# A change to a kernel

A Trainium2 kernel in raw Bass. Each change is traced through the code before it is run; then its result is given, and at the end why.

## The inputs

The reference program's inputs, by name, type and shape:

~~~text
L0_attn_input_: float32 [4, 512, 256]
L0_attn_in_proj_w: float32 [2112, 256]
L0_attn_conv1d_weight: float32 [1536, 1, 4]
L0_attn_conv1d_bias: float32 [1536]
L0_attn_z_bias: float32 [512]
L0_attn_D: float32 [64]
L0_attn_out_proj_w: float32 [256, 512]
L0_ffn_Wg1: float32 [8, 256]
L0_ffn_Wg2: float32 [8, 8]
L0_ffn_Wup: float32 [8, 128, 256]
L0_ffn_bup: float32 [8, 128]
L0_ffn_Wdown: float32 [8, 256, 128]
L0_ffn_bdown: float32 [8, 256]
L0_c: float32 [4, 256]
L0_wmod: float32 [256, 1536]
~~~

## The kernel

This version passes the check below. Parts that the changes do not touch are left out, as marked.

~~~python
from contextlib import ExitStack
import concourse.bass as bass
from concourse import mybir
P = 128
BATCH, SEQ, DM = 4, 512, 256
DI, N_HEAD, HEAD, N_GRP, D_STATE = 512, 64, 8, 8, 64
KSIZE = 4
CHUNK = 64
N_EXP, D_EXP = 8, 128
TOK = BATCH * SEQ
N_TILE = TOK // P
TPB = SEQ // P
KD = DM // P
CT_ = DI // P
N_PROJ = 4 * CT_
N_CONV = 3 * CT_
N_IN = 4 * DI + N_HEAD
EPS = 1e-5
RANGE = 60.0
G_BANK = 2
FFN_KEPT = 3
LEVELS = 8
F32 = mybir.dt.float32
BF16 = mybir.dt.bfloat16
I32 = mybir.dt.int32
ALU = mybir.AluOpType
ACT = mybir.ActivationFunctionType
AX = mybir.AxisListType
C_ID, C_ONE, C_TRI, C_RANK = 0, P, 2 * P, 2 * P + CHUNK
C_ALL = C_RANK + N_EXP * N_EXP
E_MID, E_AB, E_BH, E_AL = 0, P, 2 * P, 3 * P
E_ALL = 4 * P
S_CB = N_CONV * KSIZE
S_ZB = S_CB + N_CONV
S_D = S_ZB + CT_
S_ALL = S_D + N_HEAD
MOD_TILES = ((0, 2 * KD), (2 * KD, 6 * KD))
def program_order():
    def proj(b, *tiles):
        return [("proj", b, m) for m in tiles]
    z_tiles = range(N_CONV, N_PROJ)
    steps = [("ln1", 0), ("mod", 0), ("ln1", 1), *proj(0, 0), ("ln1", 2), ("ln1", 3), ("dt", 0), ("dt", 1),
             ("abs", 0), ("abs", 1), *proj(0, 1), *proj(0, z_tiles[0]), ("exp", 0), ("exp", 1), *proj(0, 2),
             *proj(0, z_tiles[1]), ("mod", 1), ("log", 0), ("log", 1), *proj(0, 3), ("factors", 0),
             ("factors", 1), *proj(0, 4), ("decays",), ("flag",), *proj(0, 5), ("d_dt", 0), *proj(0, 6),
             ("diag", 0), *proj(0, 7), ("gates", 0), *proj(0, 8), *proj(0, 9), *proj(0, 10), *proj(0, 11),
             *proj(0, z_tiles[2]), *proj(0, z_tiles[3])]
    rest = []
    for slot in range(BATCH + 1):
        nxt = proj(slot + 1, *range(N_CONV)) if slot + 1 < BATCH else []
        fill = [nxt[:1], (proj(slot, *z_tiles) if 0 < slot < BATCH else []) + nxt[1:]]
        ffn = []
        if slot:
# ... lines 54 to 61 left out
        if slot == BATCH:
            steps.append(("z", slot - 1, TPB - 1))
            for kind in ("out", "norm"):
                steps += rest.pop(0) if rest else []
                steps.append((kind, slot - 1, TPB - 1))
            for group in rest + ffn:
                steps += group
            break
        gaps = 5 * TPB
        queue_a, queue_b = list(fill[1]), list(ffn)
        keep = FFN_KEPT if slot == BATCH - 1 else 0
        first = list(fill[0])
        turn = [0]
        def filler(early, hid_ok):
            out = []
            if early:
# ... lines 78 to 114 left out
    kind = step[0]
# ... lines 116 to 152 left out
    if kind in ("gate1", "gate2"):
# ... lines 154 to 163 left out
def adaln_block(nc, x_d, cT_d, wmod_d, win_d, small_d, wo_d, wg1_d, wg2_d,
                wup_d, bup_d, wdn_d, bdn_d, const_d, early_d, sel_d, gen_d, out_d):
    STEPS = program_order()
    tail_from = max(n for n, s in enumerate(STEPS) if s[0] in ("out", "norm"))
    bank_of, use_no, used = {}, {}, [0] * 8
    for n, step in enumerate(STEPS):
        for job, bank in bank_jobs(step, n > tail_from).items():
# ... lines 171 to 173 left out
    for n, step in enumerate(STEPS):
        for job, bank in bank_jobs(step, n > tail_from).items():
# ... lines 176 to 179 left out
    with ExitStack() as ctx:
        def sb(name, shape, dt=F32):
            return ctx.enter_context(nc.sbuf_tensor(name, shape, dt))
        def sem(name):
            return ctx.enter_context(nc.semaphore(name))
        ps = ctx.enter_context(nc.psum_tensor("ps", [P, 8, 512], F32))
        cst = sb("cst", [P, C_ALL])
        win = sb("win", [P, KD, N_IN])
        small = sb("small", [P, S_ALL])
        cw = small[:, 0:S_CB].rearrange("p (m t) -> p m t", t=KSIZE)
# ... lines 190 to 199 left out
        sel = sb("sel", [3 * N_EXP, N_EXP, P], BF16)
        identb = sb("identb", [P, P], BF16)
# ... lines 202 to 209 left out
        conv = sb("conv", [P, 2, N_CONV, SEQ])
        sz = sb("sz", [P, CT_, SEQ])
        dt = sb("dt", [P, N_TILE, N_HEAD])
        fu = sb("fu", [P, N_TILE, N_HEAD])
# ... lines 214 to 224 left out
        yT = sb("yT", [P, 2, CT_, P])
        st = sb("st", [P, 4, 4 * CHUNK])
        scr = sb("scr", [P, 2, KD * P])
        xn = sb("xn", [P, 4, DM])
# ... lines 229 to 233 left out
        rst = sb("rst", [P, 2, 1])
        hs = sb("hs", [P, N_EXP, SEQ])
        lg = sb("lg", [P, TPB, N_EXP])
        top = sb("top", [P, TPB, N_EXP])
# ... lines 238 to 242 left out
        tl = sb("tl", [P, TPB, N_EXP])
        sc = sb("sc", [P, TPB, N_EXP])
        s3 = sb("s3", [P, TPB, 3, N_EXP], BF16)
        sT = sb("sT", [N_EXP, SEQ])
        th = sT
        s3T = sb("s3T", [3 * N_EXP, SEQ], BF16)
        g_tab = sb("g_tab", [P, 3, P])
        g_fac = sb("g_fac", [P, 2, N_HEAD])
        g_xs = sb("g_xs", [P, DI])
        g_st = sb("g_st", [P, 4 * CHUNK])
        g_dec = sb("g_dec", [P, N_HEAD // 2])
        lent = conv[:, 1].rearrange("p m t -> p (m t)")
        xin = lent[:, 0:N_TILE * DM].rearrange("p (i d) -> p i d", i=N_TILE)
        base = N_TILE * DM
        sp_t, sp_l = (lent[:, base + 1024 * k:base + 1024 * (k + 1)] for k in range(2))
        sp_w = xtok[:, :, :].rearrange("p a c -> p (a c)")
        sp_m = ytok[:, :, :].rearrange("p a c -> p (a c)")
        early = yT[:, 0].rearrange("p m t -> p (m t)")
        sel32 = xv[0:3 * N_EXP, :, :].rearrange("p a c -> p (a c)")
        wmod = hs[:, :, :].rearrange("p e t -> p (e t)")[:, 0:KD * 6 * DM].rearrange("p (k n) -> p k n", k=KD)
        dt_f = dt[:, :, :].rearrange("p i h -> p (i h)")
        fu_f = fu[:, :, :].rearrange("p i h -> p (i h)")
        fv_f = fv[:, :, :].rearrange("p i h -> p (i h)")
        fq_f = fq[:, :, :].rearrange("p i h -> p (i h)")
        ident = cst[:, C_ID:C_ID + P]
        ld_x = [sem(f"ld_x{b}") for b in range(BATCH)]
        names = ["cst", "c", "wmod0", "wmod1", "win_x", "win_bc", "win_z", "win_dt", "early", "small", "wup", "ffn"]
        ld = {n: sem("ld_" + n) for n in names}
        ld_wo = sem("ld_wo")
        ld_wd = sem("ld_wd")
        ld_bd = sem("ld_bd")
        ld_res = [sem(f"ld_res{k}") for k in range(2)]
        full = [sem(f"bank{k}_full") for k in range(8)]
        consts_made = sem("consts_made")
        consts_cast = sem("consts_cast")
        csil_ready = sem("csil_ready")
        mod_ready = sem("mod_ready")
# ... lines 280 to 288 left out
        xn_ready = sem("xn_ready")
        xn_used = sem("xn_used")
        hT_ready = sem("hT_ready")
        abs_ready = sem("abs_ready")
        relu_ready = sem("relu_ready")
        expt_ready = sem("expt_ready")
        onep_ready = sem("onep_ready")
        ln_ready = sem("ln_ready")
        dt_ready = sem("dt_ready")
        inverse_ready = sem("inverse_ready")
        q_ready = sem("q_ready")
        eclip_ready = sem("eclip_ready")
        uv_ready = sem("uv_ready")
        dec_ready = sem("dec_ready")
        clip_counted = sem("clip_counted")
        flag_ready = sem("flag_ready")
        tap0 = sem("tap0_written")
        taps = sem("taps_added")
        silu_done = sem("silu_done")
        sz_ready = sem("silu_z_ready")
        xtok_ready = sem("xtok_ready")
        btok_ready = sem("btok_ready")
        gm_ready = sem("gm_ready")
        xv_ready = sem("xv_ready")
        xq_ready = sem("xq_ready")
        st_ready = sem("st_ready")
        yo_done = sem("yo_done")
        lg_ready = sem("lg_ready")
        ytok_ready = sem("ytok_ready")
        ysum_ready = sem("ysum_ready")
        yT_ready = sem("yT_ready")
        x1_ready = sem("x1_ready")
        wog_ready = sem("wog_ready")
        wdg_ready = sem("wdg_ready")
        hid_ready = sem("hid_ready")
        th_ready = sem("th_ready")
        dl_ready = sem("dl_ready")
        tl_ready = sem("tl_ready")
        sc_ready = sem("sc_ready")
        sT_ready = sem("sT_ready")
        h_ready = sem("h_ready")
        hs_ready = sem("hs_ready")
        x2_ready = sem("x2_ready")
        g_table = sem("general_table_loaded")
        g_pe = sem("general_tensor_steps")
        g_act = sem("general_scalar_steps")
        g_dve = sem("general_vector_steps")
        stored = [sem(f"stored{k}") for k in range(2)]
        def bank(job):
            return ps[:, bank_of[job], :]
        def wait_bank(eng, job):
            eng.wait_ge(full[bank_of[job]], use_no[job] + 1)
        def done(eng, kind, tiles):
            if tiles > 0:
                where = divmod(tiles - 1, TPB)
                wait_bank(eng, (kind, 1) + where if kind == "y" else (kind,) + where)
        def halves(h):
            return slice(512 * h, 512 * h + 512)
        def tile_no(b, i):
            return b * TPB + i
        def chunks_before(b, i):
            return b * (2 * TPB - 1) + 2 * i
        def releases():
            when = {("mod", 0): (mod_ready, 1), ("mod", 1): (mod_ready, 3), "flag": (flag_ready, 1)}
            for b in range(BATCH):
                for k in range(KD):
                    when["hT", b, k] = (hT_ready, KD * b + k + 1)
                    when["hid", b, k] = (hid_ready, KD * b + k + 1)
                for m in range(N_PROJ):
                    when["proj", b, m] = ((taps, 3 * (N_CONV * b + m + 1)) if m < N_CONV
                                          else (sz_ready, CT_ * b + m - N_CONV + 1))
                when["gate1", b] = (th_ready, b + 1)
                when["gate2", b] = (lg_ready, b + 1)
                when["sT", b] = (sT_ready, 2 * b + 1)
                when["s3", b] = (sT_ready, 2 * b + 2)
                for e in range(N_EXP):
                    when["up", b, e] = (h_ready, N_EXP * b + e + 1)
                    when["bc", b, e] = (hs_ready, N_EXP * b + e + 1)
                for i in range(TPB):
                    n = tile_no(b, i)
                    when["xt", b, i] = (xtok_ready, n + 1)
                    when["bt", b, i] = (btok_ready, n + 1)
                    when["z", b, i] = (yT_ready, n + 1)
                    when["out", b, i] = (x1_ready, n + 1)
                    when["down", b, i] = (x2_ready, n + 1)
                    for a in range(2):
                        when["cb", a, b, i] = (gm_ready, 2 * n + a + 1)
                        when["st", a, b, i] = (st_ready, chunks_before(b, i) + a + 1)
                        when["y", a, b, i] = (ytok_ready, 2 * n + a + 1)
            for b in range(BATCH + 1):
                when["gates", b] = (gates_ready, b + 1)
            for h in range(2):
                when["dt", h] = (relu_ready, h + 1)
                when["E", h] = (clip_counted, h + 1)
            for n in range(4):
                when["D", n] = (dec_ready, 2 * n + 2)
            return when
        when_read = releases()
        before = {}
        for job in bank_of:
            for other in bank_of:
                if bank_of[other] == bank_of[job] and use_no[other] == use_no[job] - 1:
                    before[job] = other
        def wait_bank_free(pe, job):
            if job in before:
                pe.wait_ge(*when_read[before[job]])
        G_PRE = {"pe": 1, "act": 0, "dve": 2}
        G_LEVEL = {"pe": 5, "act": 1, "dve": 7}
        G_FIRST = {"pe": 2, "act": 3, "dve": 2}
        G_OTHER = {"pe": 4, "act": 3, "dve": 7}
        def g_before(engine, n):
            rows, i = divmod(n, TPB)
            tiles_first = rows + (1 if i else 0)
            return (n * (G_PRE[engine] + LEVELS * G_LEVEL[engine]) + tiles_first * G_FIRST[engine]
                    + (n - tiles_first) * G_OTHER[engine])
# ... lines 404 to 461 left out
        def general_act(act, b, i):
# ... lines 463 to 465 left out
            with act.Fori(0, LEVELS) as lv:
# ... lines 467 to 470 left out
                act.activation(g_fac[:, :, :].rearrange("p w h -> p (w h)"), g_bank[:, 0:2 * N_HEAD], ACT.Exp,
                               scale=-1.0).then_inc(g_act, 1)
            p, d = p + LEVELS * G_LEVEL["pe"], d + LEVELS * G_LEVEL["dve"]
            act.wait_ge(g_dve, d)
            act.dma_start(g_tab[:, :, :], g_src[LEVELS]).then_inc(g_table, 16)
            act.wait_ge(g_pe, p + 1)
            act.activation(g_fac[:, :, :].rearrange("p w h -> p (w h)"), g_bank[:, 0:2 * N_HEAD], ACT.Exp,
                           scale=-1.0).then_inc(g_act, 1)
            for par in range(2):
                rows = slice(64 * par, 64 * par + 64)
                src = ps[rows, G_BANK, 2 * N_HEAD:3 * N_HEAD].rearrange("p (j a h) -> p a j h", a=2, h=8)[:, par]
                act.activation(g_dec[rows, :].rearrange("p (j h) -> p j h", h=8), src, ACT.Exp,
                               scale=-1.0).then_inc(g_act, 1)
            act.preload_act_table(ACT.Silu)
            act.wait_ge(g_dve, g_before("dve", n + 1))
        def general_dve(dve, b, i):
# ... lines 487 to 490 left out
            def scaled(w):
                return g_fac[:, w, :, None].to_broadcast([P, N_HEAD, HEAD])
            def add_y(par, count):
                yv = y.rearrange("p (j a h d) -> p a j h d", a=2, h=8, d=HEAD)[:, par]
                u = g_fac[:, 1, :].rearrange("p (j a h) -> p a j h", a=2, h=8)[:, par]
                part = scr[:, 0, :].rearrange("p (j h d) -> p j h d", h=8, d=HEAD)
                dve.tensor_tensor(part, g_bank[:, 0:256].rearrange("p (j h d) -> p j h d", h=8, d=HEAD),
                                  u[:, :, :, None].to_broadcast([P, CT_, 8, HEAD]), ALU.mult).then_inc(g_dve, 1)
                dve.wait_ge(g_dve, count + 1)
                y3 = y.rearrange("p (j a c) -> p a j c", a=2, c=64)[:, par]
                dve.tensor_tensor(y3, y3, scr[:, 0, :].rearrange("p (j c) -> p j c", c=64),
                                  ALU.add).then_inc(g_dve, 1)
            dve.wait_ge(ytok_ready, 2 * n + 2)
            dve.wait_ge(g_pe, p0 + 1)
# ... lines 505 to 527 left out
            if i:
# ... lines 529 to 535 left out
                dve.wait_ge(g_dve, d + 6)
                dve.tensor_tensor(g_st[:, :], g_st[:, :], g_bank[:, 0:256], ALU.add).then_inc(g_dve, 1)
            else:
                dve.wait_ge(g_pe, p + 2)
                dve.tensor_copy(g_st[:, :], g_bank[:, 0:256]).then_inc(g_dve, 1)
            dve.wait_ge(g_dve, g_before("dve", n + 1))
        def g_gm(n):
            return gm[:, n % 2].rearrange("p a c -> p (a c)")
# ... lines 544 to 546 left out
        def _(sp):
            xr = x_d.rearrange("b (i p) d -> b p i d", p=P)
            outr = out_d.rearrange("b (i p) d -> b p i d", p=P)
            wmod_r = wmod_d.rearrange("(k p) n -> p k n", p=P)
            win_r = win_d.rearrange("(k p) n -> p k n", p=P)
            def load_row(b):
                sp.dma_start(xin[:, b * TPB:(b + 1) * TPB, :], xr[b]).then_inc(ld_x[b], 16)
            def load_win(name, lo, hi):
                sp.dma_start(win[:, :, lo:hi], win_r[:, :, lo:hi]).then_inc(ld[name], 16)
            load_row(0)
            sp.dma_start(csb[:, :, :], cT_d.rearrange("(k p) b -> p k b", p=P)).then_inc(ld["c"], 16)
            sp.dma_start(cst[:, :], const_d).then_inc(ld["cst"], 16)
            sp.dma_start(wmod[:, :, 0:2 * DM], wmod_r[:, :, 0:2 * DM]).then_inc(ld["wmod0"], 16)
            sp.dma_start(small[:, :], small_d).then_inc(ld["small"], 16)
            load_row(1)
            load_win("win_x", 0, DI)
            load_row(2)
            load_row(3)
            load_win("win_dt", 4 * DI, N_IN)
            load_win("win_z", 3 * DI, 4 * DI)
            sp.dma_start(early, early_d).then_inc(ld["early"], 16)
            sp.dma_start(sel32, sel_d).then_inc(ld["early"], 16)
            sp.dma_start(wmod[:, :, 2 * DM:6 * DM], wmod_r[:, :, 2 * DM:6 * DM]).then_inc(ld["wmod1"], 16)
            load_win("win_bc", DI, 3 * DI)
            for t, d in ((wg1[:, :, :], wg1_d.rearrange("(k p) e -> p k e", p=P)), (wg2[:, :], wg2_d),
                         (bup[:, :], bup_d)):
                sp.dma_start(t, d).then_inc(ld["ffn"], 16)
            sp.dma_start(wup[:, :, :], wup_d.rearrange("(k p) n -> p k n", p=P)).then_inc(ld["wup"], 16)
            wo_r = wo_d.rearrange("(j p) n -> p j n", p=P)
            wd_r = wdn_d.rearrange("e p n -> p e n")
            for b in range(BATCH + 1):
                if b < BATCH:
                    if b >= 1:
                        done(sp, "out", TPB * b)
                    sp.dma_start(wog[:, :, :], wo_r).then_inc(ld_wo, 16)
                    if b >= 2:
                        sp.wait_ge(stored[b % 2], 16 * TPB * (b // 2))
                    sp.dma_start(x1[:, b % 2], xr[b]).then_inc(ld_res[b % 2], 16)
                    if b >= 1:
                        done(sp, "down", TPB * b)
                    sp.dma_start(wdg[:, :, :], wd_r).then_inc(ld_wd, 16)
                    sp.dma_start(bdg[:, :], bdn_d).then_inc(ld_bd, 16)
                if b >= 1:
                    for i in range(TPB):
                        sp.wait_ge(x2_ready, tile_no(b - 1, i) + 1)
                        sp.dma_start(outr[b - 1][:, i, :], x1[:, (b - 1) % 2, i, :]).then_inc(
                            stored[(b - 1) % 2], 16)
            for k in range(2):
                sp.wait_ge(stored[k], 16 * TPB * (BATCH // 2))
        @block.gpsimd
        def _(pool):
            chain = [0]
            def link(ins):
                chain[0] += 1
                ins.then_inc(pool_chain, 1)
                pool.wait_ge(pool_chain, chain[0])
            def rstd(n):
                pool.wait_ge(var_ready, n + 1)
                link(pool.tensor_scalar(rst[:, n % 2], mv[:, n % 2, 1:2], EPS, None, ALU.add))
                pool.tensor_tensor(rst[:, n % 2], rst[:, n % 2], half[:, 0:1], ALU.pow).then_inc(rstd_ready, 1)
            pool.memset(half[:, :], -0.5).then_inc(consts_made, 1)
            pool.wait_ge(consts_made, 1)
            for step in STEPS:
                kind = step[0]
                if kind == "ln1":
                    b = step[1]
                    r = rst1[:, b * TPB:(b + 1) * TPB, :]
                    pool.wait_ge(var_ready, TPB * (b + 1))
                    link(pool.tensor_scalar(r, mv1[:, b * TPB:(b + 1) * TPB, 1:2], EPS, None, ALU.add))
                    pool.tensor_tensor(r, r, half[:, 0:1, None].to_broadcast([P, TPB, 1]),
                                       ALU.pow).then_inc(rstd1_ready, 1)
                elif kind == "d_dt":
                    h = step[1]
                    fq_h = fq[:, 8 * h:8 * h + 8, :]
                    pool.wait_ge(ld["small"], 16)
                    pool.wait_ge(inverse_ready, h + 1)
                    pool.tensor_tensor(fq_h, fq_h, dh.rearrange("p (o h) -> p o h", o=1).to_broadcast([P, 8, N_HEAD]),
                                       ALU.mult).then_inc(q_ready, 1)
                elif kind == "mod" and step[1] == 1:
                    pool.wait_ge(mod_ready, 4)
                    for a, which in enumerate((2, 5)):
                        g = modT[:, which * KD:(which + 1) * KD, :]
                        sgn = gsg[:, a]
                        link(pool.tensor_scalar(sgn, g, 0.0, 2.0, ALU.is_ge, ALU.mult))
                        link(pool.tensor_scalar(sgn, sgn, 1.0, None, ALU.subtract))
                        link(pool.tensor_tensor(g, g, sgn, ALU.mult))
                        link(pool.tensor_scalar(g, g, 0.25, None, ALU.max))
                        pool.tensor_tensor(g, g, sgn, ALU.mult).then_inc(gates_made, 1)
                    pool.wait_ge(ld["cst"], 16)
                    pool.wait_ge(ld["early"], 32)
                    pool.tensor_copy(sel[:, :, :], sel32.rearrange(
                        "p (e c) -> p e c", e=N_EXP)).then_inc(consts_cast, 1)
                    pool.tensor_copy(identb[:, :], ident).then_inc(consts_cast, 1)
                elif kind == "tr":
                    b, i = step[1:]
                    n = tile_no(b, i)
                    r = n % 2
                    pool.wait_ge(uv_ready, 4)
                    pool.wait_ge(q_ready, n // 8 + 1)
                    pool.wait_ge(xtok_ready, n + 1)
                    if n == 0:
                        pool.wait_ge(consts_cast, 1)
                    if n >= 2:
                        done(pool, "y", n - 1)
                    xh = xtok[:, r].rearrange("p (h d) -> p h d", d=HEAD)
                    pool.tensor_tensor(xv[:, r].rearrange("p (h d) -> p h d", d=HEAD), xh,
                                       fv[:, n, :, None].to_broadcast([P, N_HEAD, HEAD]),
                                       ALU.mult).then_inc(xv_ready, 1)
                    pool.wait_ge(xv_ready, n + 1)
                    pool.tensor_tensor(xh, xh, fq[:, n, :, None].to_broadcast([P, N_HEAD, HEAD]),
                                       ALU.mult).then_inc(xq_ready, 1)
                elif kind == "norm":
                    rstd(N_TILE + tile_no(*step[1:]))
                elif kind == "fold_out":
                    b = step[1]
                    pool.wait_ge(gates_ready, b + 1)
                    pool.wait_ge(ld_wo, 16 * (b + 1))
                    pool.tensor_tensor(wog[:, :, :], wog[:, :, :], gates[:, 0:1, :].to_broadcast([P, CT_, DM]),
                                       ALU.mult).then_inc(wog_ready, 1)
                elif kind == "fold_down":
                    b = step[1]
                    pool.wait_ge(ld_wd, 16 * (b + 1))
                    pool.wait_ge(ld_bd, 16 * (b + 1))
                    pool.wait_ge(gates_ready, b + 2)
                    pool.tensor_tensor(wdg[:, :, :], wdg[:, :, :],
                                       gates[:, 1:2, :].to_broadcast([P, N_EXP, DM]),
                                       ALU.mult).then_inc(wdg_ready, 1)
                    pool.tensor_tensor(bdg[:, :], bdg[:, :], gates[0:N_EXP, 1, :],
                                       ALU.mult).then_inc(wdg_ready, 1)
        @block.scalar
        def _(act):
            pending = []
            hold_silu = False
            def silu_conv():
                b, m = pending.pop(0)
                act.wait_ge(taps, 3 * (N_CONV * b + m + 1))
                dst = conv[:, b % 2, m, :]
                act.activation(dst, dst, ACT.Silu).then_inc(silu_done, 1)
            out_of_range = [None]
            act.wait_ge(ld["c"], 16)
            act.activation(csil[:, :, :], csb[:, :, :], ACT.Silu).then_inc(csil_ready, 1)
            for step in STEPS:
                kind = step[0]
                if kind == "ln1":
                    b = step[1]
                    act.wait_ge(mod_ready, 2)
                    for k in range(KD):
                        wait_bank(act, ("hT", b, k))
                        act.activation(hT[:, k, b * SEQ:(b + 1) * SEQ], bank(("hT", b, k)), ACT.Identity,
                                       bias=modT[:, k, b:b + 1],
                                       scale=modT[:, KD + k, b:b + 1]).then_inc(hT_ready, 1)
                elif kind == "abs":
                    h = step[1]
                    wait_bank(act, ("dt", h))
                    act.activation(sp_t[:, halves(h)], bank(("dt", h)), ACT.Abs).then_inc(abs_ready, 1)
                elif kind == "exp":
                    h = step[1]
                    hold_silu = True
                    act.wait_ge(abs_ready, h + 1)
                    act.activation(sp_t[:, halves(h)], sp_t[:, halves(h)], ACT.Exp,
                                   scale=-1.0).then_inc(expt_ready, 1)
                    if h == 1:
                        for h in range(2):
                            act.wait_ge(onep_ready, h + 1)
                            act.activation(sp_l[:, halves(h)], sp_w[:, halves(h)], ACT.Ln).then_inc(ln_ready, 1)
                elif kind == "factors":
                    h = step[1]
                    s = halves(h)
                    act.wait_ge(eclip_ready, h + 1)
                    act.activation(fu_f[:, s], sp_l[:, s], ACT.Exp, scale=-1.0).then_inc(uv_ready, 1)
                    act.activation(fv_f[:, s], sp_l[:, s], ACT.Exp).then_inc(uv_ready, 1)
                elif kind == "flag":
# ... lines 719 to 721 left out
                elif kind == "decays":
                    for n in range(4):
                        which, h = n // 2, n % 2
                        wait_bank(act, ("D", n))
                        cnt = 8 if n < 3 else 7
                        for par in range(2):
                            rows = slice(64 * par, 64 * par + 64)
                            src = ps[rows, bank_of[("D", n)], 0:cnt * N_HEAD].rearrange(
                                "p (i j a h) -> p i j a h", j=CT_, a=2, h=8)[:, :, :, par, :]
                            dst = dec[rows, 8 * h:8 * h + cnt, which, :].rearrange("p i (j h) -> p i j h", h=8)
                            ins = act.activation(dst, src, ACT.Exp, scale=-1.0)
                            ins.then_inc(dec_ready, 1)
                elif kind == "proj":
                    b, m = step[1:]
                    wait_bank(act, step)
                    if (b, m) == (0, N_CONV):
                        act.wait_ge(ld["small"], 16)
                    if m == 0:
                        if b >= 2:
                            done(act, "y", TPB * (b - 1))
                        if b == 1:
                            act.wait_ge(xn_ready, N_TILE)
                            act.wait_ge(clip_counted, 2)
                            act.wait_ge(uv_ready, 4)
                            act.wait_ge(consts_cast, 2)
                            act.wait_ge(dec_ready, 8)
                    if m < N_CONV:
                        act.activation(conv[:, b % 2, m, :], bank(step), ACT.Identity, bias=cb[:, m:m + 1],
                                       scale=cw[:, m, KSIZE - 1:KSIZE]).then_inc(tap0, 1)
                    else:
                        if m == N_CONV and b:
                            act.wait_ge(yT_ready, TPB * b)
                        act.activation(sz[:, m - N_CONV, :], bank(step), ACT.Silu,
                                       bias=zb[:, m - N_CONV:m - N_CONV + 1]).then_inc(sz_ready, 1)
                    while pending and not hold_silu:
                        silu_conv()
                    if m < N_CONV:
                        pending.append((b, m))
                elif kind == "gates":
                    b = step[1]
                    wait_bank(act, step)
                    act.wait_ge(wog_ready, b)
                    if b >= 2:
                        act.wait_ge(wdg_ready, 2 * (b - 1))
                    lo, hi = (DM if b == BATCH else 0), (DM if b == 0 else 2 * DM)
                    act.activation(gates[:, :, :].rearrange("p a d -> p (a d)")[:, lo:hi], bank(step)[:, lo:hi],
                                   ACT.Copy).then_inc(gates_ready, 1)
                elif kind == "tr":
                    b, i = step[1:]
                    n = tile_no(b, i)
                    while i == 0 and pending:
                        silu_conv()
                    wait_bank(act, ("xt", b, i))
                    if n == 0:
                        act.wait_ge(clip_counted, 2)
                    if n >= 2:
                        act.wait_ge(ysum_ready, n - 1)
                    act.activation(xtok[:, n % 2, :], bank(("xt", b, i)), ACT.Copy).then_inc(xtok_ready, 1)
                    wait_bank(act, ("bt", b, i))
                    if n >= 2:
                        done(act, "y", n - 1)
                    act.activation(btok[:, n % 2, :], bank(("bt", b, i)), ACT.Copy).then_inc(btok_ready, 1)
                elif kind == "y":
                    with act.If(out_of_range[0] > 0):
                        general_act(act, *step[1:])
                elif kind == "hid":
                    b = step[1]
                    act.wait_ge(mod_ready, 4)
                    for k in range(KD):
                        wait_bank(act, ("hid", b, k))
                        act.activation(hT[:, k, b * SEQ:(b + 1) * SEQ], bank(("hid", b, k)), ACT.Identity,
                                       bias=modT[:, 3 * KD + k, b:b + 1],
                                       scale=modT[:, 4 * KD + k, b:b + 1]).then_inc(hid_ready, 1)
                elif kind == "gate1":
                    wait_bank(act, step)
                    done(act, "down", TPB * step[1])
                    act.activation(th[:, :], bank(step)[0:N_EXP, :], ACT.Tanh).then_inc(th_ready, 1)
                elif kind == "score":
                    b = step[1]
                    act.wait_ge(dl_ready, b + 1)
                    act.activation(tl[:, :, :], dl[:, :, :], ACT.Tanh, scale=0.5).then_inc(tl_ready, 1)
                elif kind == "spread":
                    b = step[1]
# ... lines 805 to 807 left out
                    wait_bank(act, ("sT", b))
                    act.activation(sT[:, :], bank(("sT", b))[0:N_EXP, :], ACT.Copy).then_inc(sT_ready, 1)
                    wait_bank(act, ("s3", b))
                    act.activation(s3T[:, :], bank(("s3", b))[0:3 * N_EXP, 0:256].bitcast(BF16),
                                   ACT.Copy).then_inc(sT_ready, 1)
                elif kind == "up":
                    b, e = step[1:]
                    wait_bank(act, step)
                    if (b, e) == (0, 0):
                        act.wait_ge(ld["ffn"], 48)
                    if b >= 1 and e == 0:
                        done(act, "down", TPB * b)
                    act.activation(hs[:, e, :], bank(step), ACT.Silu, bias=bup[:, e:e + 1]).then_inc(h_ready, 1)
        @block.vector
        def _(dve):
            chain = [0]
            def link(ins):
                chain[0] += 1
                ins.then_inc(dve_chain, 1)
                dve.wait_ge(dve_chain, chain[0])
            def stats(src, n):
                if n >= 2:
                    dve.wait_ge(xn_ready, n - 1)
                link(dve.bn_stats(bns[:, n % 2, :], src))
                dve.bn_aggr(mv[:, n % 2, :], bns[:, n % 2, :]).then_inc(var_ready, 1)
            def row_stats(b):
                dve.wait_ge(ld_x[b], 16)
                for i in range(TPB):
                    chain[0] += 1
                    dve.bn_stats(bns1[:, b % 2, i, :], xin[:, tile_no(b, i), :]).then_inc(dve_chain, 1)
                for i in range(TPB):
                    dve.wait_ge(dve_chain, chain[0] - TPB + 1 + i)
                    dve.bn_aggr(mv1[:, tile_no(b, i), :], bns1[:, b % 2, i, :]).then_inc(var_ready, 1)
            def normalize(src, n):
                if n < N_TILE:
                    mean, rstd = mv1[:, n, 0:1], rst1[:, n, 0:1]
                    dve.wait_ge(rstd1_ready, n // TPB + 1)
                else:
                    mean, rstd = mv[:, n % 2, 0:1], rst[:, n % 2, 0:1]
                    dve.wait_ge(rstd_ready, n - N_TILE + 1)
                dve.wait_ge(var_ready, n + 1)
                if n >= 4:
                    group, i = divmod(n - 4, TPB)
                    if i < TPB - 1:
                        dve.wait_ge(xn_used, (TPB - 1) * group + i + 1)
                    else:
                        wait_bank(dve, ("hT", group, 1) if group < BATCH else ("hid", group - BATCH, 1))
                dve.tensor_scalar(xn[:, n % 4, :], src, mean, rstd,
                                  ALU.subtract, ALU.mult).then_inc(xn_ready, 1)
            out_of_range = [None]
            pending = []
            def older_taps():
                b, m = pending.pop()
                c = N_CONV * b + m
                dve.wait_ge(tap0, c + 1)
                for s in range(1, KSIZE):
                    if s > 1:
                        dve.wait_ge(taps, 3 * c + s - 1)
                    dst = conv[:, b % 2, m, s:SEQ]
                    dve.scalar_tensor_tensor(
                        out=dst, in0=bank(("proj", b, m))[:, 0:SEQ - s], scalar=cw[:, m, KSIZE - 1 - s:KSIZE - s],
                        in1=dst, op0=ALU.mult, op1=ALU.add).then_inc(taps, 1)
            row_stats(0)
            for step in STEPS:
                kind = step[0]
                if pending and (kind == "proj" or kind == "tr" and step[2] == 0):
                    older_taps()
                due = bool(pending)
                if kind == "mod":
                    half_no = step[1]
                    wait_bank(dve, step)
                    lo, hi = MOD_TILES[half_no]
                    dve.tensor_copy(modT[:, lo:hi, :].rearrange("p m b -> p (m b)"),
                                    bank(step)[:, lo * BATCH:hi * BATCH]).then_inc(mod_ready, 1)
                    dve.wait_ge(mod_ready, 2 * half_no + 1)
                    which = (1, 4)[half_no]
                    m = modT[:, which * KD:(which + 1) * KD, :]
                    dve.tensor_scalar(m, m, 1.0, None, ALU.add).then_inc(mod_ready, 1)
                elif kind == "ln1":
                    b = step[1]
# ... lines 888 to 892 left out
                elif kind == "exp":
                    h = step[1]
                    s = halves(h)
                    dve.wait_ge(expt_ready, h + 1)
                    dve.tensor_scalar(sp_w[:, s], sp_t[:, s], 1.0, None, ALU.add).then_inc(onep_ready, 1)
                    dve.wait_ge(onep_ready, h + 1)
                    link(dve.scalar_tensor_tensor(out=sp_m[:, s], in0=sp_w[:, s], scalar=1.0, in1=sp_t[:, s],
# ... lines 900 to 902 left out
                elif kind == "log":
# ... lines 904 to 906 left out
                    dve.tensor_tensor(dt_f[:, halves(h)], sp_l[:, halves(h)], sp_m[:, halves(h)],
                                      ALU.add).then_inc(dt_ready, 1)
                elif kind == "factors":
                    h = step[1]
# ... lines 911 to 981 left out
                elif kind == "y":
# ... lines 983 to 998 left out
                    dve.tensor_tensor(ytok[:, n % 2, :], ytok[:, n % 2, :], xtok[:, n % 2, :],
                                      ALU.add).then_inc(ysum_ready, 1)
                elif kind == "z":
                    b, i = step[1:]
# ... lines 1003 to 1010 left out
                elif kind == "out":
# ... lines 1012 to 1015 left out
                    r = x1[:, b % 2, i, :]
                    dve.tensor_tensor(r, bank(step)[:, 0:DM], r, ALU.add).then_inc(x1_ready, 1)
                    dve.wait_ge(x1_ready, n + 1)
                    stats(r, N_TILE + n)
# ... lines 1020 to 1065 left out
                elif kind == "down":
# ... lines 1067 to 1070 left out
                    dve.wait_ge(xn_ready, N_TILE + n + 1)
                    dve.tensor_tensor(r, bank(step)[:, 0:DM], r, ALU.add).then_inc(x2_ready, 1)
                if due and pending:
                    older_taps()
        @block.tensor
        def _(pe):
            def tile_cols(i):
                return slice(i * P, (i + 1) * P)
# ... lines 1079 to 1092 left out
            out_of_range = [None]
            pe.wait_ge(ld["cst"], 16)
            for step in STEPS:
                kind = step[0]
                if kind == "mod":
                    pe.wait_ge(ld[("wmod0", "wmod1")[step[1]]], 16)
                    pe.wait_ge(csil_ready, 1)
                    wait_bank_free(pe, step)
# ... lines 1101 to 1107 left out
                elif kind == "dt":
                    h = step[1]
                    job = ("dt", h)
                    pe.wait_ge(ld["win_dt"], 16)
                    wait_bank_free(pe, job)
                    for i in range(8):
# ... lines 1114 to 1119 left out
                elif kind == "factors":
                    h = step[1]
                    job = ("E", h)
                    pe.wait_ge(dt_ready, h + 1)
                    pe.wait_ge(ld["early"], 32)
                    wait_bank_free(pe, job)
                    pe.matmul(bank(job), early[:, E_MID:E_MID + P], dt_f[:, 512 * h:512 * h + 512],
# ... lines 1127 to 1149 left out
                elif kind == "proj":
                    b, m = step[1:]
                    wait_bank_free(pe, step)
                    if b == 0 and m in (0, CT_, N_CONV):
                        pe.wait_ge(ld[{0: "win_x", CT_: "win_bc", N_CONV: "win_z"}[m]], 16)
                    pe.wait_ge(hT_ready, KD * (b + 1))
                    for k in range(KD):
# ... lines 1157 to 1172 left out
                elif kind == "tr":
                    b, i = step[1:]
                    pe.wait_ge(silu_done, N_CONV * (b + 1))
                    for job, base in ((("xt", b, i), 0), (("bt", b, i), CT_)):
                        wait_bank_free(pe, job)
# ... lines 1178 to 1268 left out
                elif kind == "gate1":
                    b = step[1]
                    wait_bank_free(pe, step)
                    pe.wait_ge(hid_ready, KD * (b + 1))
                    pe.wait_ge(ld["ffn"], 48)
                    for k in range(KD):
                        ins = pe.matmul(bank(step)[0:N_EXP, :], wg1[:, k, :], hT[:, k, b * SEQ:(b + 1) * SEQ],
# ... lines 1276 to 1285 left out
                elif kind == "spread":
# ... lines 1287 to 1294 left out
                    wait_bank_free(pe, job)
                    pe.wait_ge(consts_cast, 2)
                    dst = bank(job)[0:3 * N_EXP, 0:256].bitcast(BF16)
                    for i in range(TPB):
                        ins = pe.transpose(dst[:, tile_cols(i)], s3[:, i].rearrange("p a e -> p (a e)"), identb[:, :])
                    ins.then_inc(full[bank_of[job]], 1)
                elif kind == "up":
                    b, e = step[1:]
                    wait_bank_free(pe, step)
                    pe.wait_ge(ld["wup"], 16)
                    pe.wait_ge(hid_ready, KD * (b + 1))
                    for k in range(KD):
# ... lines 1307 to 1309 left out
                elif kind == "bc":
                    b, e = step[1:]
                    wait_bank_free(pe, step)
                    pe.wait_ge(sT_ready, 2 * b + 2)
                    pe.matmul(bank(step), sel[:, e, :], s3T[:, :], start=True, stop=True).then_inc(
                        full[bank_of[step]], 1)
                elif kind == "down":
# ... lines 1317 to 1328 left out
    early = np.zeros((P, E_ALL), np.float32)
# ... lines 1330 to 1345 left out
    sel = s[0:3 * N_EXP].reshape(3 * N_EXP, N_EXP * P)
# ... lines 1347 to 1367 left out
def kernel(**inputs):
# ... lines 1369 to 1373 left out
    def by_tile(v):
        return cont(np.moveaxis(v.reshape((-1, P) + v.shape[1:]), 0, 1))
# ... lines 1376 to 1396 left out
    args = [nc.dram_tensor(n, v.shape, mybir.dt.from_np(v.dtype), kind="ExternalInput").ap()
            for n, v in arrays.items()]
    args.append(nc.dram_tensor("out", (BATCH, SEQ, DM), F32, kind="ExternalOutput").ap())
# ... lines 1400 to 1403 left out
~~~

## The check

Each version is built for the chip and then run in the instruction-level simulator with its race detector on. The run must end, and the outputs must be finite and agree with the reference within bounds. A version can fail by a data race, a semaphore race, a deadlock, NaN or inf, wrong values, a read of memory that it has not written, or a refusal by the build. The simulator fills memory that was never written with NaN and refuses most reads of bytes that still belong to an earlier tile.

## Change 1, to the kernel above

~~~diff
--- before.py
+++ after.py
@@ -19,6 +19,7 @@
 RANGE = 60.0
 G_BANK = 2
 FFN_KEPT = 3
+TAPS_0 = 2
 LEVELS = 8
 F32 = mybir.dt.float32
 BF16 = mybir.dt.bfloat16
@@ -258,6 +259,7 @@
         sp_w = xtok[:, :, :].rearrange("p a c -> p (a c)")
         sp_m = ytok[:, :, :].rearrange("p a c -> p (a c)")
         early = yT[:, 0].rearrange("p m t -> p (m t)")
+        tap3 = st[:, :, :].rearrange("p a c -> p (a c)").rearrange("p (a t) -> p a t", a=2)
         sel32 = xv[0:3 * N_EXP, :, :].rearrange("p a c -> p (a c)")
         wmod = hs[:, :, :].rearrange("p e t -> p (e t)")[:, 0:KD * 6 * DM].rearrange("p (k n) -> p k n", k=KD)
         dt_f = dt[:, :, :].rearrange("p i h -> p (i h)")
@@ -304,6 +306,8 @@
         flag_ready = sem("flag_ready")
         tap0 = sem("tap0_written")
         taps = sem("taps_added")
+        tap3_written = sem("tap3_written")
+        tap3_added = sem("tap3_added")
         silu_done = sem("silu_done")
         sz_ready = sem("silu_z_ready")
         xtok_ready = sem("xtok_ready")
@@ -342,6 +346,8 @@
             if tiles > 0:
                 where = divmod(tiles - 1, TPB)
                 wait_bank(eng, (kind, 1) + where if kind == "y" else (kind,) + where)
+        def taps_after(b, m):
+            return TAPS_0 * (m + 1) if b == 0 else TAPS_0 * N_CONV + 3 * (N_CONV * (b - 1) + m + 1)
         def halves(h):
             return slice(512 * h, 512 * h + 512)
         def tile_no(b, i):
@@ -355,7 +361,7 @@
                     when["hT", b, k] = (hT_ready, KD * b + k + 1)
                     when["hid", b, k] = (hid_ready, KD * b + k + 1)
                 for m in range(N_PROJ):
-                    when["proj", b, m] = ((taps, 3 * (N_CONV * b + m + 1)) if m < N_CONV
+                    when["proj", b, m] = ((taps, taps_after(b, m)) if m < N_CONV
                                           else (sz_ready, CT_ * b + m - N_CONV + 1))
                 when["gate1", b] = (th_ready, b + 1)
                 when["gate2", b] = (lg_ready, b + 1)
@@ -615,6 +621,12 @@
                     link(pool.tensor_scalar(r, mv1[:, b * TPB:(b + 1) * TPB, 1:2], EPS, None, ALU.add))
                     pool.tensor_tensor(r, r, half[:, 0:1, None].to_broadcast([P, TPB, 1]),
                                        ALU.pow).then_inc(rstd1_ready, 1)
+                elif kind == "proj" and step[1] == 0 and step[2] < N_CONV:
+                    m = step[2]
+                    pool.wait_ge(tap3_written, m + 1)
+                    pool.wait_ge(taps, taps_after(0, m))
+                    dst = conv[:, 0, m, KSIZE - 1:SEQ]
+                    pool.tensor_tensor(dst, dst, tap3[:, m % 2, 0:SEQ - KSIZE + 1], ALU.add).then_inc(tap3_added, 1)
                 elif kind == "d_dt":
                     h = step[1]
                     fq_h = fq[:, 8 * h:8 * h + 8, :]
@@ -632,11 +644,6 @@
                         link(pool.tensor_tensor(g, g, sgn, ALU.mult))
                         link(pool.tensor_scalar(g, g, 0.25, None, ALU.max))
                         pool.tensor_tensor(g, g, sgn, ALU.mult).then_inc(gates_made, 1)
-                    pool.wait_ge(ld["cst"], 16)
-                    pool.wait_ge(ld["early"], 32)
-                    pool.tensor_copy(sel[:, :, :], sel32.rearrange(
-                        "p (e c) -> p e c", e=N_EXP)).then_inc(consts_cast, 1)
-                    pool.tensor_copy(identb[:, :], ident).then_inc(consts_cast, 1)
                 elif kind == "tr":
                     b, i = step[1:]
                     n = tile_no(b, i)
@@ -679,7 +686,9 @@
             hold_silu = False
             def silu_conv():
                 b, m = pending.pop(0)
-                act.wait_ge(taps, 3 * (N_CONV * b + m + 1))
+                act.wait_ge(taps, taps_after(b, m))
+                if b == 0:
+                    act.wait_ge(tap3_added, m + 1)
                 dst = conv[:, b % 2, m, :]
                 act.activation(dst, dst, ACT.Silu).then_inc(silu_done, 1)
             out_of_range = [None]
@@ -695,6 +704,11 @@
                         act.activation(hT[:, k, b * SEQ:(b + 1) * SEQ], bank(("hT", b, k)), ACT.Identity,
                                        bias=modT[:, k, b:b + 1],
                                        scale=modT[:, KD + k, b:b + 1]).then_inc(hT_ready, 1)
+                elif kind == "mod" and step[1] == 1:
+                    act.wait_ge(ld["cst"], 16)
+                    act.wait_ge(ld["early"], 32)
+                    act.activation(sel[:, :, :].rearrange("p e c -> p (e c)"), sel32, ACT.Copy).then_inc(consts_cast, 1)
+                    act.activation(identb[:, :], ident, ACT.Copy).then_inc(consts_cast, 1)
                 elif kind == "abs":
                     h = step[1]
                     wait_bank(act, ("dt", h))
@@ -745,6 +759,11 @@
                             act.wait_ge(uv_ready, 4)
                             act.wait_ge(consts_cast, 2)
                             act.wait_ge(dec_ready, 8)
+                    if b == 0 and m < N_CONV:
+                        if m >= 2:
+                            act.wait_ge(tap3_added, m - 1)
+                        act.activation(tap3[:, m % 2, :], bank(step), ACT.Identity,
+                                       scale=cw[:, m, 0:1]).then_inc(tap3_written, 1)
                     if m < N_CONV:
                         act.activation(conv[:, b % 2, m, :], bank(step), ACT.Identity, bias=cb[:, m:m + 1],
                                        scale=cw[:, m, KSIZE - 1:KSIZE]).then_inc(tap0, 1)
@@ -858,11 +877,11 @@
             pending = []
             def older_taps():
                 b, m = pending.pop()
-                c = N_CONV * b + m
-                dve.wait_ge(tap0, c + 1)
-                for s in range(1, KSIZE):
+                dve.wait_ge(tap0, N_CONV * b + m + 1)
+                count = TAPS_0 if b == 0 else KSIZE - 1
+                for s in range(1, count + 1):
                     if s > 1:
-                        dve.wait_ge(taps, 3 * c + s - 1)
+                        dve.wait_ge(taps, taps_after(b, m) - count + s - 1)
                     dst = conv[:, b % 2, m, s:SEQ]
                     dve.scalar_tensor_tensor(
                         out=dst, in0=bank(("proj", b, m))[:, 0:SEQ - s], scalar=cw[:, m, KSIZE - 1 - s:KSIZE - s],
~~~

### Trace

**Step 1. The diff, hunk by hunk.**
- `TAPS_0 = 2`: number of older taps the vector engine adds for row 0.
- `tap3`: a view of `st`, [P, 4, 256] F32 = 1024 floats, as [P, 2, 512].
- Two semaphores, `tap3_written` and `tap3_added`.
- `taps_after(b, m)`: new count for `taps`, used in `when["proj", b, m]`, in `silu_conv` and in `older_taps`.
- Pool: a branch for `proj` with b = 0 and m < 12 adds `tap3` to `conv[:, 0, m, 3:SEQ]`. The casts to `sel` and `identb` leave its `mod` 1 branch.
- Scalar: `silu_conv` also waits `tap3_added`. A `mod` 1 branch makes the two casts. Row 0 `proj` gains an activation into `tap3`.
- Vector: `older_taps` runs two taps for row 0 and three elsewhere.

**Step 2. Counts of `taps`.** Row 0: m = 0 gives 2, m = 1 gives 4, m = 11 gives 24. Row 1, m = 0: 24 + 3 = 27. Row 3, m = 11: 24 + 3·36 = 132. Inner wait for (0, 0), s = 2: `taps_after - 2 + 2 - 1` = 1, one tap added. For (1, 0), s = 3: 27 - 3 + 2 = 26, which is 24 plus two taps. All the increments come from the vector engine, in order. The counts agree.

**Step 3. Tap arithmetic.** The old loop at s = 3 added `bank[:, 0:SEQ - 3]` times `cw[:, m, 0:1]` to `conv[..., 3:SEQ]`. The scalar engine now writes `bank * cw[:, m, 0:1]`, and Pool adds columns 0:509 to 3:512. Both operands are [128, 509], and Pool touches SBUF only, so the operands are legal. The bias occurs once, in the `tap0` activation.

**Step 4. Is `cw` loaded when tap 3 reads it?** The new activation stands directly before the `tap0` activation, which reads `cw` and `cb` from the same `small` DMA. No wait lies between the two, so whatever orders the DMA before the second orders it before the first.

**Step 5. Can the bank be reused, or the vector engine collide with the tap 3 read?** `older_taps` waits `tap0`, whose activation follows tap 3 on the scalar queue; the Trainium skill's PSUM page calls that queue strict FIFO. PE then waits `taps`. This is the expected order.

**Step 6. `tap3` slots.** m = 0 and 1 write slots 0 and 1. At m = 2 the scalar engine waits `tap3_added >= 1`, so Pool has read slot 0; at m = 11 it waits 10, covering m = 9. Later real writes to `st` follow `tr` on PE, which waits `silu_done` for 12 tiles, each after its `tap3_added`. The lines that write `st` are left out, but state products come from a PE step behind that one.

**Step 7. The moved casts.** The removed Pool waits are `ld["cst"]` and `ld["early"]`; the scalar branch carries both, with the full 32 for two DMAs. `sel` is viewed as [24, 1024] and `sel32` is [24, 1024]. Pool's first overwrite of `xv` still waits `consts_cast >= 1`, so the DMA and the cast read both precede it. PE still waits 2 before using `identb`. SP reaches those loads without any wait. The casts hold.

**Step 8. Does Pool's new wait block work that the vector engine needs?** Pool walks `STEPS` in order. The opening is `("ln1", 0), ("mod", 0), ("ln1", 1), *proj(0, 0), ("ln1", 2), ("ln1", 3)`. At `proj(0, 0)` Pool now executes `pool.wait_ge(taps, taps_after(0, m))`, that is `taps >= 2`. Only after it can Pool reach `("ln1", 2)` and make the third increment of `rstd1_ready`.

On the vector side, at `proj(0, 0)` `pending` is empty when `due = bool(pending)` is taken, so `due` is False and no taps are issued in that step. The append itself is left out, but `older_taps` pops from `pending`. At the next step, `("ln1", 2)`, the first test needs `kind == "proj"` or a `tr` with i = 0, so it does not fire. `due` becomes True, the `ln1` body runs, and only then does `if due and pending: older_taps()` issue the taps of (0, 0).

**Step 9. What does that body wait for?** The rest of the vector `ln1` branch is left out. The printed `normalize` says, for n < 16, `dve.wait_ge(rstd1_ready, n // TPB + 1)`. Row 2 has n = 8 to 11, so the wait is `rstd1_ready >= 3`. The scalar `ln1` step for row 2 waits bank `("hT", 2, k)`, which needs row 2 normalized, and `row_stats(0)` before the loop fits a body that normalizes row b in step b. On that reading the vector engine waits for Pool's third `rstd1_ready`.

**Step 10. Closing the circle.** Pool has incremented `rstd1_ready` twice (rows 0 and 1) and stands at `taps >= 2`, with `taps` at 0. The vector engine stands at `rstd1_ready >= 3`, with the taps of (0, 0) queued behind it. Both queues are in order and no other engine increments either semaphore. In the old code Pool had no `proj` branch, so it passed straight to `("ln1", 2)`.

**Step 11. Remaining places.** m = 1 is followed by `proj(0, 12)`, where the vector engine pops at once; m = 2 is likewise followed by a `proj` before `mod` 1. Those do not need Pool first. The scalar wait `tap3_added >= m - 1` closes no circle of its own.

**Step 12. Weighing.** Arithmetic, counts, aliasing and casts hold on the printed lines. The Pool wait at `proj(0, 0)` stands ahead of the row 2 statistics that the vector engine needs before it adds the awaited taps. This is met early and depends on no timing. The one reservation is the unseen `ln1` body. The forecast is a deadlock between Pool and the vector engine.

Verdict before the run: it deadlocks (chance of passing: 8 in 100).

### Result

The version deadlocked.

~~~text
DeadlockException: Deadlock detected!
simulate(): machine quiescent with 12 timeline(s) still parked — deadlock:
  Core 0: DVE waits for PL, PL waits for DVE.
  The program has branches, so an instruction said to be still to come may never run.
  Core 0: DVE is stuck at I-1623 (EventSemaphore, just before kernel.py:874): rstd1_ready (Sem140) is 2 and must be >= 3. PL I-147 (TensorTensor, kernel.py:622) would add 1, but comes 2 instructions after I-143, where PL is stuck; 1 more instruction would add to it.
  Core 0: PL is stuck at I-143 (TensorTensor, kernel.py:629): taps_added (Sem159) is 0 and must be >= 2. DVE I-1651 (TensorScalarPtr, kernel.py:886) would add 1, but comes 16 instructions after I-1623, where DVE is stuck; 131 more instructions would add to it.
  Core 0: ACT is stuck at I-436 (Activation, kernel.py:704): bank2_full (Sem123) is 1 and must be >= 2. PE 
~~~

## Trying a fix

Steps 8 to 10 found it: DVE has `rstd1_ready` 2, needs 3 from PL I-147; PL has `taps_added` 0, needs 2, behind DVE I-1623. The repair must issue pending taps before the `ln1` body; the vector loop's test does this in one line.

~~~diff
--- before.py
+++ after.py
@@ -890,5 +890,5 @@
             for step in STEPS:
                 kind = step[0]
-                if pending and (kind == "proj" or kind == "tr" and step[2] == 0):
+                if pending and (kind in ("proj", "ln1") or kind == "tr" and step[2] == 0):
                     older_taps()
                 due = bool(pending)
~~~

At `("ln1", 2)` the vector engine now needs only `tap0` from the scalar step before it, so `taps` reaches 2, Pool adds tap 3 and goes on to the third `rstd1_ready`. The counts stay as they were. The remaining risk is a left-out vector body, such as that of `d_dt`, that likewise waits for Pool ahead of its taps, or a race that the deadlock hid. A pass is likely. Chance of passing: 85 in 100.

The patched version passed the check.

The run confirms that the circle is gone; the patched version was not run on a chip. The patch cures the fault by a change of order in one queue: row 2's `ln1` body on the vector engine now follows the taps of `proj(0, 0)`. "must issue" is too strong: deferring Pool's add past `("ln1", 2)` also breaks the circle. "needs only `tap0`" omits `dve.wait_ge(taps, ...)`, met by its own first add.

## Why change 1 failed

The Pool and vector queues are each in order, so a wait in one may not stand ahead of an increment that the other needs before it can make the awaited one; the rule comes from the code and the message. Before the change Pool had no `proj` branch, so it reached `("ln1", 2)` without waiting for the taps of `proj(0, 0)`.

A chip would hang too, since the Trainium skill's page on debugging hangs lists unsatisfiable semaphore waits as a cause; that is not run.

The trace in hindsight. The forecast was right, and steps 8 to 10 decided it. Recounted: `taps_after` gives 2, 24, 27 and 132 as step 2 states, and `tap3` holds 1024 floats.

Step 9 rested on the left-out vector `ln1` body; the message settles that doubt, since DVE stops on `rstd1_ready >= 3` with the taps still to come. Step 6 leaned on left-out lines that write `st`; the patched version keeps `tap3`, the counts and the moved casts unchanged, so the check has no objection to them. Step 11 passes over m = 3 to 7, which are also followed by steps other than `proj`; their vector bodies are partly left out, and the patched run met no circle there.

To carry over. When a wait is added to an in-order queue, as when part of a deferred operation moves to another engine, check whether it stands ahead of an increment on which the awaited work depends, directly or through other engines. Trace the point where the deferred work really issues, not the step that names it.
